# Splitting the feature load into eight half-width pieces rounded on VectorE, with the raw-ring, hi_ready and lo_ready counts rebased

A Trainium2 kernel in raw Bass, reviewed for correctness before it was run.

## The reference

~~~python
import numpy as np
import jax
import jax.numpy as jnp
def _softmax(x, axis=-1):
    return jax.nn.softmax(x, axis=axis)
def _gelu(x):
    return jax.nn.gelu(x, approximate=True)
def _silu(x):
    return jax.nn.silu(x)
def _sigmoid(x):
    return jax.nn.sigmoid(x)
def _layernorm(x, axis=-1, eps=1e-5):
    m = jnp.mean(x, axis=axis, keepdims=True)
    v = jnp.var(x, axis=axis, keepdims=True)
    return (x - m) / jnp.sqrt(v + eps)
def _scatter_add(tgt, idx, src, axis=0):
    return tgt.at[idx].add(src)
def _segment_sum(src, seg, n):
    return jax.ops.segment_sum(src, seg, n)
kernel_name = 'mk_adj_resnorm_d1_adj_128_79b7ce'
def setup_inputs(seed: int = 0):
    np.random.seed(seed)
    _w = jnp.asarray
    def _rec_inputs():
        import jax
        import jax.numpy as jnp
        _gk = jax.random.key(seed)
        x = -0.001003 + 1 * jax.random.normal(jax.random.fold_in(_gk, 1), (8192, 128), jnp.float32)
        _w = (1.0 + jnp.arange(8192, dtype=jnp.float32)) ** -0.5
        _w = _w / _w.mean()
        _pij = jnp.clip(0.000488281 * _w[:, None] * _w[None, :], 0.0, 1.0)
        _a = jax.random.uniform(jax.random.fold_in(_gk, 2), (8192, 8192)) < _pij
        _a = jnp.logical_or(_a, jnp.swapaxes(_a, -1, -2))
        _a = jnp.logical_or(_a, jnp.eye(8192, dtype=bool))
        _af = _a.astype(jnp.float32)
        _af = _af * jax.random.uniform(jax.random.fold_in(_gk, 3), (8192, 8192), jnp.float32, 0.05, 5.41998)
        adj = _af
        return x, adj
    x, adj = _rec_inputs()
    def _L0_gnn_setup():
        import jax, jax.numpy as jnp
        import numpy as np
        N = 12288
        F_IN = 128
        F_OUT = 128
        key = jax.random.key(seed)
        k1, k2, k3, k4, k5, k6, k7 = jax.random.split(key, 7)
        stdv = 1.0 / np.sqrt(F_OUT)
        return {'feats': jax.random.normal(k1, (N, F_IN), dtype=jnp.float32), 'node_adj': jax.random.normal(k2, (N, N), dtype=jnp.float32), 'edge_adj': jax.random.normal(k3, (N, N), dtype=jnp.float32), 'node_weight': jax.random.uniform(k4, (2 * F_IN, F_OUT), dtype=jnp.float32, minval=-stdv, maxval=stdv), 'node_bias': jax.random.uniform(k5, (F_OUT,), dtype=jnp.float32, minval=-stdv, maxval=stdv), 'edge_weight': jax.random.uniform(k6, (F_IN, F_OUT), dtype=jnp.float32, minval=-stdv, maxval=stdv), 'edge_bias': jax.random.uniform(k7, (F_OUT,), dtype=jnp.float32, minval=-stdv, maxval=stdv)}
    _L0_gnn_all = _L0_gnn_setup()
    _L0_gnn_in = {k: v for k, v in _L0_gnn_all.items() if k in ('node_weight', 'node_bias', 'edge_weight', 'edge_bias', )}
    del _L0_gnn_all
    return {
        "x": x,
        "adj": adj,
        "L0_gnn_node_weight": _L0_gnn_in["node_weight"],
        "L0_gnn_node_bias": _L0_gnn_in["node_bias"],
        "L0_gnn_edge_weight": _L0_gnn_in["edge_weight"],
        "L0_gnn_edge_bias": _L0_gnn_in["edge_bias"],
    }
def reference(x, adj, L0_gnn_node_weight, L0_gnn_node_bias, L0_gnn_edge_weight, L0_gnn_edge_bias):
    import jax
    import jax.numpy as jnp
    def _L0_gnn_ref(feats, node_adj, edge_adj, node_weight, node_bias, edge_weight, edge_bias):
        import jax, jax.numpy as jnp
        import numpy as np
        N = 12288
        F_IN = 128
        F_OUT = 128
        pos = (node_adj > 0).astype(feats.dtype)
        neg = (node_adj < 0).astype(feats.dtype)
        node_support = jnp.concatenate([pos @ feats, neg @ feats], axis=1)
        node_output = node_support @ node_weight + node_bias
        edge_support = edge_adj @ feats
        edge_output = edge_support @ edge_weight + edge_bias
        return jax.nn.relu(node_output) + edge_output
    x = _layernorm(x + _L0_gnn_ref(x, adj, adj, L0_gnn_node_weight, L0_gnn_node_bias, L0_gnn_edge_weight, L0_gnn_edge_bias), axis=-1)
    return x
_drawn_inputs = setup_inputs
def setup_inputs(seed=0):
    import zlib
    import numpy as np
    out = dict(_drawn_inputs(seed))
    spreads = {}
    factors = {'L0_gnn_node_bias': 6.535, 'L0_gnn_edge_bias': 4.537}
    for name, (base, spread) in spreads.items():
        noise = np.random.default_rng([zlib.crc32(name.encode()), seed]).standard_normal(out[name].shape)
        drawn = base * np.exp(spread * noise) if base else spread * noise
        out[name] = jnp.asarray(drawn.astype(out[name].dtype))
    for name, factor in factors.items():
        out[name] = (out[name] * factor).astype(out[name].dtype)
    return out
~~~

## The kernel before

This version passed the check below.

~~~python
from contextlib import ExitStack
import numpy as np
import concourse.bass as bass
from concourse import mybir
F32 = mybir.dt.float32
F32R = mybir.dt.float32r
BF16 = mybir.dt.bfloat16
I32 = mybir.dt.int32
ALU = mybir.AluOpType
ACT = mybir.ActivationFunctionType
AX = mybir.AxisListType
P = 128
COLS = 512
TILES = 4
WIDE = TILES * COLS
RAW_RING = 4
SPLIT_RING = 4
POS_RING = 2
EPS = 1e-5
NEG_SCALE = -(2.0 ** 64)
X_ROWS, X_BIASED, NODE_BIASED, NODE_ADDED, EDGE_ADDED, MEAN_VAR, RSTD, NORMED = range(1, 9)
EPI_STEPS = NORMED
X_LEAD = 2
PROJECT_AT, SUM_AT, STATS_AT, SQRT_AT, NORM_AT, STORE_AT = 1, 5, 6, 7, 8, 12
def adj_resnorm(nc, adj, x, w_node, b_node, w_edge, b_edge, out):
    BLOCKS, UNITS = adj.shape[0], adj.shape[1]
    F = w_edge.shape[0]
    SUBS = COLS // P
    X_LOADS = x.shape[1] // WIDE
    X_SPAN = UNITS // X_LOADS
    ROUNDS = UNITS // RAW_RING
    assert X_LOADS % RAW_RING == 0 and SUBS * F == COLS
    assert UNITS % RAW_RING == 0 and UNITS % SPLIT_RING == 0 and UNITS % POS_RING == 0
    with ExitStack() as stack:
        def sbuf(name, shape, dtype):
            return stack.enter_context(nc.sbuf_tensor(name, shape, dtype))
        def psum(name, shape, dtype):
            return stack.enter_context(nc.psum_tensor(name, shape, dtype))
        def semaphore(name):
            return stack.enter_context(nc.semaphore(name))
        x_hi = sbuf("x_hi", [P, x.shape[1]], F32R)
        x_lo = sbuf("x_lo", [P, x.shape[1]], F32R)
        raw = sbuf("raw", [P, RAW_RING, WIDE], F32)
        adj_hi = sbuf("adj_hi", [P, SPLIT_RING, WIDE], F32R)
        adj_lo = sbuf("adj_lo", [P, SPLIT_RING, WIDE], F32R)
        pos = sbuf("pos", [P, POS_RING, WIDE], F32R)
        neg = sbuf("neg", [P, WIDE], F32R)
        relu_out = sbuf("relu_out", [P, 2, WIDE], BF16)
        neg_sums = sbuf("neg_sums", [P, BLOCKS * UNITS], F32)
        neg_total = sbuf("neg_total", [P, 1], F32)
        ones = sbuf("ones", [P, 1], F32)
        none_negative = sbuf("none_negative", [1, 1], I32)
        pos_support = sbuf("pos_support", [P, COLS], F32)
        neg_support = sbuf("neg_support", [P, COLS], F32)
        edge_support = sbuf("edge_support", [P, COLS], F32)
        w_pos_sb = sbuf("w_pos_sb", [P, F], F32)
        w_neg_sb = sbuf("w_neg_sb", [P, F], F32)
        w_edge_sb = sbuf("w_edge_sb", [P, F], F32)
        b_node_sb = sbuf("b_node_sb", [P, F], F32)
        b_edge_sb = sbuf("b_edge_sb", [P, F], F32)
        eps_sb = sbuf("eps_sb", [P, 1], F32)
        x_rows = sbuf("x_rows", [P, SUBS, F], F32)
        summed = sbuf("summed", [P, SUBS, F], F32)
        normed = sbuf("normed", [P, SUBS, F], F32)
        stats = sbuf("stats", [P, SUBS, 6], F32)
        mean_var = sbuf("mean_var", [P, SUBS, 2], F32)
        std = sbuf("std", [P, SUBS], F32)
        rstd = sbuf("rstd", [P, SUBS], F32)
        pos_ps = psum("pos_ps", [P, COLS], F32)
        neg_ps = psum("neg_ps", [P, COLS], F32)
        edge_ps = psum("edge_ps", [P, COLS], F32)
        node_out_ps = psum("node_out_ps", [P, SUBS, F], F32)
        edge_out_ps = psum("edge_out_ps", [P, SUBS, F], F32)
        total_ps = psum("total_ps", [1, 1], F32)
        raw_loaded = [semaphore(f"raw_loaded_{slot}") for slot in range(RAW_RING)]
        weights_loaded = semaphore("weights_loaded")
        constants_set = semaphore("constants_set")
        hi_ready = semaphore("hi_ready")
        lo_ready = semaphore("lo_ready")
        pos_ready = semaphore("pos_ready")
        neg_ready = semaphore("neg_ready")
        pos_used = semaphore("pos_used")
        neg_used = semaphore("neg_used")
        split_used = semaphore("split_used")
        pos_evicted = semaphore("pos_evicted")
        neg_evicted = semaphore("neg_evicted")
        edge_evicted = semaphore("edge_evicted")
        node_projected = semaphore("node_projected")
        edge_projected = semaphore("edge_projected")
        epi_step = semaphore("epi_step")
        std_ready = semaphore("std_ready")
        stored = semaphore("stored")
        summed_up = semaphore("summed_up")
        total_ready = semaphore("total_ready")
        flag_ready = semaphore("flag_ready")
        block = stack.enter_context(nc.Block())
        opening = []
        for u in range(UNITS):
            if u == 0 or (u + X_LEAD) % X_SPAN == 0 and u + X_LEAD < UNITS:
                opening.append(("x", (u + X_LEAD) // X_SPAN))
            opening.append(("adj", u))
        def arrived(b, u):
            return b * (16 * ROUNDS) + 16 * (u // RAW_RING + 1 + X_LOADS // RAW_RING)
        def units(b, u):
            return b * UNITS + (u + 1)
        def split(b, u):
            return b * UNITS + (X_LOADS + u + 1)
        def step(b, s):
            return b * EPI_STEPS + s
        def tile(t):
            return slice(t * COLS, (t + 1) * COLS)
        def x_tile(xs, u, t):
            k = u * TILES + t
            return xs[:, k * F:(k + 1) * F]
        @block.sync
        def _(sp):
            def load_unit(b, src, u):
                sp.wait_ge(lo_ready, units(b, u))
                sp.dma_start(raw[:, u % RAW_RING], adj[src, u]).then_inc(raw_loaded[u % RAW_RING], 16)
            def store_block(b, dst):
                sp.wait_ge(epi_step, step(b, NORMED))
                sp.dma_start(out[dst], normed[:].rearrange("p s f -> p (s f)")).then_inc(stored, 16)
            for n, (what, i) in enumerate(opening):
                if n >= RAW_RING:
                    sp.wait_ge(lo_ready, n - RAW_RING + 1)
                src = adj[0, i] if what == "adj" else x[:, i * WIDE:(i + 1) * WIDE]
                sp.dma_start(raw[:, n % RAW_RING], src).then_inc(raw_loaded[n % RAW_RING], 16)
            with sp.Fori(1, BLOCKS) as b:
                for u in range(UNITS):
                    load_unit(b, b, u)
                    if u == STORE_AT:
                        store_block(b - 1, b - 1)
            store_block(BLOCKS - 1, BLOCKS - 1)
            sp.wait_ge(flag_ready, 1)
            with sp.If(sp.value_load(none_negative[0:1, 0:1]) == 0):
                with sp.Fori(BLOCKS, 2 * BLOCKS) as b:
                    for u in range(UNITS):
                        load_unit(b, b - BLOCKS, u)
                    store_block(b, b - BLOCKS)
                sp.wait_ge(stored, 2 * BLOCKS * 16)
            with sp.Else():
                sp.wait_ge(stored, BLOCKS * 16)
        @block.gpsimd
        def _(pool):
            pool.memset(eps_sb[:], EPS).then_inc(constants_set, 1)
            pool.memset(ones[:], 1.0).then_inc(constants_set, 1)
            pool.dma_start(w_pos_sb[:], w_node[0:F, :]).then_inc(weights_loaded, 16)
            pool.dma_start(w_neg_sb[:], w_node[F:2 * F, :]).then_inc(weights_loaded, 16)
            pool.dma_start(w_edge_sb[:], w_edge).then_inc(weights_loaded, 16)
            pool.dma_start(b_node_sb[:], b_node.partition_broadcast(P)).then_inc(weights_loaded, 16)
            pool.dma_start(b_edge_sb[:], b_edge.partition_broadcast(P)).then_inc(weights_loaded, 16)
        @block.scalar
        def _(act):
            def add_up_negatives(b, u, slot):
                act.activation(relu_out[:, u % 2], raw[:, slot], ACT.Relu, scale=NEG_SCALE,
                               accum_out=neg_sums[:, bass.ds(b * UNITS + u, 1)])
            def round_unit(u, slot):
                act.activation(adj_hi[:, u % SPLIT_RING], raw[:, slot], ACT.Copy).then_inc(hi_ready, 1)
            def evict_edge(b):
                act.wait_ge(split_used, units(b, UNITS - 1))
                act.activation(edge_support[:], edge_ps[:], ACT.Copy).then_inc(edge_evicted, 1)
            def sqrt_var(b):
                act.wait_ge(epi_step, step(b, MEAN_VAR))
                act.activation(std[:], mean_var[:, :, 1], ACT.Sqrt, bias=eps_sb[:]).then_inc(std_ready, 1)
            act.wait_ge(constants_set, 2)
            act.activation(std[:, 0:1], eps_sb[:], ACT.Sqrt)
            for n, (what, i) in enumerate(opening):
                act.wait_ge(raw_loaded[n % RAW_RING], 16 * (n // RAW_RING + 1))
                if what == "x":
                    act.activation(x_hi[:, i * WIDE:(i + 1) * WIDE], raw[:, n % RAW_RING], ACT.Copy).then_inc(hi_ready, 1)
                    continue
                if i >= 2:
                    act.wait_ge(hi_ready, n - 1)
                add_up_negatives(0, i, n % RAW_RING)
                if i >= SPLIT_RING:
                    act.wait_ge(split_used, units(0, i - SPLIT_RING))
                round_unit(i, n % RAW_RING)
            with act.Fori(1, BLOCKS) as b:
                for u in range(UNITS):
                    act.wait_ge(raw_loaded[u % RAW_RING], arrived(b, u))
                    act.wait_ge(hi_ready, split(b, u - 2))
                    add_up_negatives(b, u, u % RAW_RING)
                    if u == SPLIT_RING - 1:
                        evict_edge(b - 1)
                    act.wait_ge(split_used, units(b, u - SPLIT_RING))
                    round_unit(u, u % RAW_RING)
                    if u == SQRT_AT:
                        sqrt_var(b - 1)
            evict_edge(BLOCKS - 1)
            sqrt_var(BLOCKS - 1)
            act.wait_ge(flag_ready, 1)
            with act.If(act.value_load(none_negative[0:1, 0:1]) == 0):
                with act.Fori(BLOCKS, 2 * BLOCKS) as b:
                    for u in range(UNITS):
                        act.wait_ge(raw_loaded[u % RAW_RING], arrived(b, u))
                        act.wait_ge(split_used, units(b, u - SPLIT_RING))
                        round_unit(u, u % RAW_RING)
                    evict_edge(b)
                    sqrt_var(b)
        @block.vector
        def _(dve):
            def mask_positive(u, slot):
                dve.tensor_scalar(pos[:, u % POS_RING], raw[:, slot], 0.0, None, ALU.is_gt).then_inc(pos_ready, 1)
            def mask_negative(slot):
                dve.tensor_scalar(neg[:], raw[:, slot], 0.0, None, ALU.is_lt).then_inc(neg_ready, 1)
            def split_unit(u, slot):
                dve.tensor_tensor(adj_lo[:, u % SPLIT_RING], raw[:, slot],
                                  adj_hi[:, u % SPLIT_RING].bitcast(F32), ALU.subtract).then_inc(lo_ready, 1)
            def evict_pos(b):
                dve.wait_ge(pos_used, units(b, UNITS - 1))
                dve.tensor_copy(pos_support[:], pos_ps[:]).then_inc(pos_evicted, 1)
            def as_rows(xs, rows):
                return xs[:, bass.ds(rows * COLS, COLS)].bitcast(F32).rearrange("p (s f) -> p s f", f=F)
            def add_up(b, rows):
                dve.tensor_tensor(x_rows[:], as_rows(x_hi, rows), as_rows(x_lo, rows), ALU.add).then_inc(epi_step, 1)
                dve.wait_ge(epi_step, step(b, X_ROWS))
                dve.tensor_tensor(x_rows[:], x_rows[:], b_edge_sb[:].unsqueeze(1).broadcast_to([P, SUBS, F]),
                                  ALU.add).then_inc(epi_step, 1)
                dve.wait_ge(node_projected, b + 1)
                dve.tensor_tensor(summed[:], node_out_ps[:], b_node_sb[:].unsqueeze(1).broadcast_to([P, SUBS, F]),
                                  ALU.add).then_inc(epi_step, 1)
                dve.wait_ge(epi_step, step(b, NODE_BIASED))
                dve.scalar_tensor_tensor(summed[:], summed[:], 0.0, x_rows[:], ALU.max, ALU.add).then_inc(epi_step, 1)
                dve.wait_ge(epi_step, step(b, NODE_ADDED))
                dve.wait_ge(edge_projected, b + 1)
                dve.tensor_tensor(summed[:], summed[:], edge_out_ps[:], ALU.add).then_inc(epi_step, 1)
            def mean_and_var(b):
                dve.wait_ge(epi_step, step(b, EDGE_ADDED))
                for s in range(SUBS):
                    dve.bn_stats(stats[:, s], summed[:, s])
                dve.drain()
                for s in range(SUBS):
                    last = dve.bn_aggr(mean_var[:, s], stats[:, s])
                last.then_inc(epi_step, 1)
            def normalise(b):
                dve.wait_ge(std_ready, b + 1)
                dve.reciprocal(rstd[:], std[:]).then_inc(epi_step, 1)
                dve.wait_ge(epi_step, step(b, RSTD))
                for s in range(SUBS):
                    last = dve.tensor_scalar(normed[:, s], summed[:, s], mean_var[:, s, 0:1], rstd[:, s:s + 1],
                                             ALU.subtract, ALU.mult)
                last.then_inc(epi_step, 1)
            for n, (what, i) in enumerate(opening):
                slot = n % RAW_RING
                dve.wait_ge(raw_loaded[slot], 16 * (n // RAW_RING + 1))
                if what == "x":
                    dve.wait_ge(hi_ready, n + 1)
                    dve.tensor_tensor(x_lo[:, i * WIDE:(i + 1) * WIDE], raw[:, slot],
                                      x_hi[:, i * WIDE:(i + 1) * WIDE].bitcast(F32), ALU.subtract).then_inc(lo_ready, 1)
                    continue
                if i >= POS_RING:
                    dve.wait_ge(pos_used, units(0, i - POS_RING))
                mask_positive(i, slot)
                dve.wait_ge(hi_ready, n + 1)
                split_unit(i, slot)
            dve.wait_ge(weights_loaded, 5 * 16)
            with dve.Fori(1, BLOCKS) as b:
                for u in range(UNITS):
                    if u == POS_RING - 1:
                        evict_pos(b - 1)
                    dve.wait_ge(raw_loaded[u % RAW_RING], arrived(b, u))
                    dve.wait_ge(pos_used, units(b, u - POS_RING))
                    mask_positive(u, u % RAW_RING)
                    dve.wait_ge(hi_ready, split(b, u))
                    split_unit(u, u % RAW_RING)
                    if u == SUM_AT:
                        add_up(b - 1, b - 1)
                    if u == STATS_AT:
                        mean_and_var(b - 1)
                    if u == NORM_AT:
                        normalise(b - 1)
                dve.wait_ge(stored, b * 16)
            dve.wait_ge(hi_ready, split(BLOCKS - 1, UNITS - 1))
            dve.reduce_sum(neg_total[:], neg_sums[:], AX.X).then_inc(summed_up, 1)
            evict_pos(BLOCKS - 1)
            add_up(BLOCKS - 1, BLOCKS - 1)
            mean_and_var(BLOCKS - 1)
            normalise(BLOCKS - 1)
            dve.wait_ge(total_ready, 1)
            dve.tensor_scalar(none_negative[:], total_ps[:], 0.0, None, ALU.is_equal).then_inc(flag_ready, 1)
            dve.wait_ge(flag_ready, 1)
            with dve.If(dve.value_load(none_negative[0:1, 0:1]) == 0):
                with dve.Fori(BLOCKS, 2 * BLOCKS) as b:
                    for u in range(UNITS):
                        dve.wait_ge(raw_loaded[u % RAW_RING], arrived(b, u))
                        dve.wait_ge(pos_used, units(b, u - POS_RING))
                        mask_positive(u, u % RAW_RING)
                        mask_negative(u % RAW_RING)
                        dve.wait_ge(hi_ready, split(b, u))
                        split_unit(u, u % RAW_RING)
                        dve.wait_ge(neg_used, units(b - BLOCKS, u))
                    evict_pos(b)
                    dve.tensor_copy(neg_support[:], neg_ps[:]).then_inc(neg_evicted, 1)
                    dve.wait_ge(stored, b * 16)
                    add_up(b, b - BLOCKS)
                    mean_and_var(b)
                    normalise(b)
        @block.tensor
        def _(pe):
            def times_mask(mask, out_ps, u, used):
                for t in range(TILES):
                    first, last = (u, t) == (0, 0), (u, t) == (UNITS - 1, TILES - 1)
                    pe.matmul(out_ps[:], x_tile(x_hi, u, t), mask[:, tile(t)], start=first, stop=False)
                    mm = pe.matmul(out_ps[:], x_tile(x_lo, u, t), mask[:, tile(t)], start=False, stop=last)
                mm.then_inc(used, 1)
            def times_adj(u):
                hi, lo = adj_hi[:, u % SPLIT_RING], adj_lo[:, u % SPLIT_RING]
                for t in range(TILES):
                    first, last = (u, t) == (0, 0), (u, t) == (UNITS - 1, TILES - 1)
                    pe.matmul(edge_ps[:], x_tile(x_hi, u, t), hi[:, tile(t)], start=first, stop=False)
                    pe.matmul(edge_ps[:], x_tile(x_hi, u, t), lo[:, tile(t)], start=False, stop=False)
                    mm = pe.matmul(edge_ps[:], x_tile(x_lo, u, t), hi[:, tile(t)], start=False, stop=last)
                mm.then_inc(split_used, 1)
            def project(b, with_neg):
                pe.wait_ge(pos_evicted, b + 1)
                if with_neg:
                    pe.wait_ge(neg_evicted, b - (BLOCKS - 1))
                for s in range(SUBS):
                    rows = slice(s * P, (s + 1) * P)
                    mm = pe.matmul(node_out_ps[:, s], pos_support[:, rows], w_pos_sb[:], start=True, stop=not with_neg)
                    if with_neg:
                        mm = pe.matmul(node_out_ps[:, s], neg_support[:, rows], w_neg_sb[:], start=False, stop=True)
                mm.then_inc(node_projected, 1)
                pe.wait_ge(edge_evicted, b + 1)
                for s in range(SUBS):
                    rows = slice(s * P, (s + 1) * P)
                    mm = pe.matmul(edge_out_ps[:, s], edge_support[:, rows], w_edge_sb[:], start=True, stop=True)
                mm.then_inc(edge_projected, 1)
            for n, (what, u) in enumerate(opening):
                if what == "x":
                    pe.wait_ge(lo_ready, n + 1)
                    continue
                pe.wait_ge(pos_ready, units(0, u))
                times_mask(pos[:, u % POS_RING], pos_ps, u, pos_used)
                pe.wait_ge(lo_ready, n + 1)
                times_adj(u)
            pe.wait_ge(weights_loaded, 5 * 16)
            with pe.Fori(1, BLOCKS) as b:
                for u in range(UNITS):
                    if u == 0:
                        pe.wait_ge(pos_evicted, b)
                    pe.wait_ge(pos_ready, units(b, u))
                    times_mask(pos[:, u % POS_RING], pos_ps, u, pos_used)
                    if u == 0:
                        pe.wait_ge(edge_evicted, b)
                    pe.wait_ge(lo_ready, split(b, u))
                    times_adj(u)
                    if u == PROJECT_AT:
                        project(b - 1, False)
            pe.wait_ge(constants_set, 2)
            pe.wait_ge(summed_up, 1)
            pe.matmul(total_ps[:], neg_total[:], ones[:], start=True, stop=True).then_inc(total_ready, 1)
            project(BLOCKS - 1, False)
            pe.wait_ge(flag_ready, 1)
            with pe.If(pe.value_load(none_negative[0:1, 0:1]) == 0):
                with pe.Fori(BLOCKS, 2 * BLOCKS) as b:
                    for u in range(UNITS):
                        if u == 0:
                            pe.wait_ge(pos_evicted, b)
                        pe.wait_ge(pos_ready, units(b, u))
                        times_mask(pos[:, u % POS_RING], pos_ps, u, pos_used)
                        pe.wait_ge(neg_ready, units(b - BLOCKS, u))
                        times_mask(neg, neg_ps, u, neg_used)
                        if u == 0:
                            pe.wait_ge(edge_evicted, b)
                        pe.wait_ge(lo_ready, split(b, u))
                        times_adj(u)
                    project(b, True)
def kernel(x, adj, L0_gnn_node_weight, L0_gnn_node_bias, L0_gnn_edge_weight, L0_gnn_edge_bias):
    import concourse.bacc as bacc
    from concourse.bass_utils import run_bass_kernel_spmd
    N, F = x.shape
    blocks, units = N // COLS, N // (TILES * P)
    arrays = {
        "adj": np.ascontiguousarray(
            np.asarray(adj).reshape(blocks, COLS, units, TILES, P).transpose(0, 2, 4, 3, 1)
        ).reshape(blocks, units, P, WIDE),
        "x": np.ascontiguousarray(np.asarray(x).reshape(N // P, P, F).transpose(1, 0, 2)).reshape(P, N // P * F),
        "w_node": np.ascontiguousarray(L0_gnn_node_weight),
        "b_node": np.ascontiguousarray(L0_gnn_node_bias),
        "w_edge": np.ascontiguousarray(L0_gnn_edge_weight),
        "b_edge": np.ascontiguousarray(L0_gnn_edge_bias),
    }
    nc = bacc.Bacc("TRN2", target_bir_lowering=False, num_devices=1)
    args = [nc.dram_tensor(n, a.shape, F32, kind="ExternalInput").ap() for n, a in arrays.items()]
    out = nc.dram_tensor("out", (blocks, P, COLS // P * F), F32, kind="ExternalOutput").ap()
    adj_resnorm(nc, *args, out)
    result = run_bass_kernel_spmd(nc, [arrays], core_ids=[0]).results[0]["out"]
    return np.ascontiguousarray(result.reshape(blocks, P, COLS // P, F).transpose(0, 2, 1, 3)).reshape(N, F)
~~~

## The change

The change shortens the start of the kernel by loading `x` in eight pieces of `X_WIDE` = 1024 columns instead of four of 2048, each after the first arriving one unit before it is needed. VectorE now makes both the rounded part `x_hi` and the residue `x_lo`, so ScalarE handles only adjacency units. `hi_ready` therefore counts adjacency units alone, `lo_ready` still counts every entry of the raw ring, and a new semaphore `x_rounded` orders VectorE's rounding before its own subtraction.

~~~diff
--- before.py
+++ after.py
@@ -12,22 +12,23 @@
 P = 128
 COLS = 512
 TILES = 4
 WIDE = TILES * COLS
+X_WIDE = WIDE // 2
 RAW_RING = 4
 SPLIT_RING = 4
 POS_RING = 2
 EPS = 1e-5
 NEG_SCALE = -(2.0 ** 64)
 X_ROWS, X_BIASED, NODE_BIASED, NODE_ADDED, EDGE_ADDED, MEAN_VAR, RSTD, NORMED = range(1, 9)
 EPI_STEPS = NORMED
-X_LEAD = 2
+X_LEAD = 1
 PROJECT_AT, SUM_AT, STATS_AT, SQRT_AT, NORM_AT, STORE_AT = 1, 5, 6, 7, 8, 12
 def adj_resnorm(nc, adj, x, w_node, b_node, w_edge, b_edge, out):
     BLOCKS, UNITS = adj.shape[0], adj.shape[1]
     F = w_edge.shape[0]
     SUBS = COLS // P
-    X_LOADS = x.shape[1] // WIDE
+    X_LOADS = x.shape[1] // X_WIDE
     X_SPAN = UNITS // X_LOADS
     ROUNDS = UNITS // RAW_RING
     assert X_LOADS % RAW_RING == 0 and SUBS * F == COLS
     assert UNITS % RAW_RING == 0 and UNITS % SPLIT_RING == 0 and UNITS % POS_RING == 0
@@ -74,8 +75,9 @@
         total_ps = psum("total_ps", [1, 1], F32)
         raw_loaded = [semaphore(f"raw_loaded_{slot}") for slot in range(RAW_RING)]
         weights_loaded = semaphore("weights_loaded")
         constants_set = semaphore("constants_set")
+        x_rounded = semaphore("x_rounded")
         hi_ready = semaphore("hi_ready")
         lo_ready = semaphore("lo_ready")
         pos_ready = semaphore("pos_ready")
         neg_ready = semaphore("neg_ready")
@@ -114,18 +116,19 @@
             return xs[:, k * F:(k + 1) * F]
         @block.sync
         def _(sp):
             def load_unit(b, src, u):
-                sp.wait_ge(lo_ready, units(b, u))
+                sp.wait_ge(lo_ready, split(b, u - RAW_RING))
                 sp.dma_start(raw[:, u % RAW_RING], adj[src, u]).then_inc(raw_loaded[u % RAW_RING], 16)
             def store_block(b, dst):
                 sp.wait_ge(epi_step, step(b, NORMED))
                 sp.dma_start(out[dst], normed[:].rearrange("p s f -> p (s f)")).then_inc(stored, 16)
             for n, (what, i) in enumerate(opening):
                 if n >= RAW_RING:
                     sp.wait_ge(lo_ready, n - RAW_RING + 1)
-                src = adj[0, i] if what == "adj" else x[:, i * WIDE:(i + 1) * WIDE]
-                sp.dma_start(raw[:, n % RAW_RING], src).then_inc(raw_loaded[n % RAW_RING], 16)
+                src, dst = (adj[0, i], raw[:, n % RAW_RING]) if what == "adj" else (
+                    x[:, i * X_WIDE:(i + 1) * X_WIDE], raw[:, n % RAW_RING, 0:X_WIDE])
+                sp.dma_start(dst, src).then_inc(raw_loaded[n % RAW_RING], 16)
             with sp.Fori(1, BLOCKS) as b:
                 for u in range(UNITS):
                     load_unit(b, b, u)
                     if u == STORE_AT:
@@ -164,22 +167,21 @@
                 act.activation(std[:], mean_var[:, :, 1], ACT.Sqrt, bias=eps_sb[:]).then_inc(std_ready, 1)
             act.wait_ge(constants_set, 2)
             act.activation(std[:, 0:1], eps_sb[:], ACT.Sqrt)
             for n, (what, i) in enumerate(opening):
+                if what == "x":
+                    continue
                 act.wait_ge(raw_loaded[n % RAW_RING], 16 * (n // RAW_RING + 1))
-                if what == "x":
-                    act.activation(x_hi[:, i * WIDE:(i + 1) * WIDE], raw[:, n % RAW_RING], ACT.Copy).then_inc(hi_ready, 1)
-                    continue
                 if i >= 2:
-                    act.wait_ge(hi_ready, n - 1)
+                    act.wait_ge(hi_ready, units(0, i - 2))
                 add_up_negatives(0, i, n % RAW_RING)
                 if i >= SPLIT_RING:
                     act.wait_ge(split_used, units(0, i - SPLIT_RING))
                 round_unit(i, n % RAW_RING)
             with act.Fori(1, BLOCKS) as b:
                 for u in range(UNITS):
                     act.wait_ge(raw_loaded[u % RAW_RING], arrived(b, u))
-                    act.wait_ge(hi_ready, split(b, u - 2))
+                    act.wait_ge(hi_ready, units(b, u - 2))
                     add_up_negatives(b, u, u % RAW_RING)
                     if u == SPLIT_RING - 1:
                         evict_edge(b - 1)
                     act.wait_ge(split_used, units(b, u - SPLIT_RING))
@@ -243,16 +245,17 @@
             for n, (what, i) in enumerate(opening):
                 slot = n % RAW_RING
                 dve.wait_ge(raw_loaded[slot], 16 * (n // RAW_RING + 1))
                 if what == "x":
-                    dve.wait_ge(hi_ready, n + 1)
-                    dve.tensor_tensor(x_lo[:, i * WIDE:(i + 1) * WIDE], raw[:, slot],
-                                      x_hi[:, i * WIDE:(i + 1) * WIDE].bitcast(F32), ALU.subtract).then_inc(lo_ready, 1)
+                    cols, loaded = slice(i * X_WIDE, (i + 1) * X_WIDE), raw[:, slot, 0:X_WIDE]
+                    dve.tensor_copy(x_hi[:, cols], loaded).then_inc(x_rounded, 1)
+                    dve.wait_ge(x_rounded, i + 1)
+                    dve.tensor_tensor(x_lo[:, cols], loaded, x_hi[:, cols].bitcast(F32), ALU.subtract).then_inc(lo_ready, 1)
                     continue
                 if i >= POS_RING:
                     dve.wait_ge(pos_used, units(0, i - POS_RING))
                 mask_positive(i, slot)
-                dve.wait_ge(hi_ready, n + 1)
+                dve.wait_ge(hi_ready, units(0, i))
                 split_unit(i, slot)
             dve.wait_ge(weights_loaded, 5 * 16)
             with dve.Fori(1, BLOCKS) as b:
                 for u in range(UNITS):
@@ -260,18 +263,18 @@
                         evict_pos(b - 1)
                     dve.wait_ge(raw_loaded[u % RAW_RING], arrived(b, u))
                     dve.wait_ge(pos_used, units(b, u - POS_RING))
                     mask_positive(u, u % RAW_RING)
-                    dve.wait_ge(hi_ready, split(b, u))
+                    dve.wait_ge(hi_ready, units(b, u))
                     split_unit(u, u % RAW_RING)
                     if u == SUM_AT:
                         add_up(b - 1, b - 1)
                     if u == STATS_AT:
                         mean_and_var(b - 1)
                     if u == NORM_AT:
                         normalise(b - 1)
                 dve.wait_ge(stored, b * 16)
-            dve.wait_ge(hi_ready, split(BLOCKS - 1, UNITS - 1))
+            dve.wait_ge(hi_ready, units(BLOCKS - 1, UNITS - 1))
             dve.reduce_sum(neg_total[:], neg_sums[:], AX.X).then_inc(summed_up, 1)
             evict_pos(BLOCKS - 1)
             add_up(BLOCKS - 1, BLOCKS - 1)
             mean_and_var(BLOCKS - 1)
@@ -285,9 +288,9 @@
                         dve.wait_ge(raw_loaded[u % RAW_RING], arrived(b, u))
                         dve.wait_ge(pos_used, units(b, u - POS_RING))
                         mask_positive(u, u % RAW_RING)
                         mask_negative(u % RAW_RING)
-                        dve.wait_ge(hi_ready, split(b, u))
+                        dve.wait_ge(hi_ready, units(b, u))
                         split_unit(u, u % RAW_RING)
                         dve.wait_ge(neg_used, units(b - BLOCKS, u))
                     evict_pos(b)
                     dve.tensor_copy(neg_support[:], neg_ps[:]).then_inc(neg_evicted, 1)
~~~

## The check

The check is the build for the chip, then a run in the instruction-level simulator with its race detector on. The run must end, and the outputs must be finite and agree with the reference within bounds. The ways it can end:

A. it passes
B. a data race: two accesses to the same memory (SBUF, PSUM or DRAM) that nothing orders, a PSUM bank conflict among them
C. a semaphore race: a wait that different increments can meet, or an increment or clear that is not ordered with a wait and can change what the wait sees
D. deadlock or hang: instructions wait on each other for ever, whether the build finds the cycle, the simulator stops, or the run times out
E. NaN or inf turns up in an output or on the way
F. wrong values: finite, but they differ from the reference by more than the check allows
G. a read of memory that was never written or still holds another tile's data, or an access out of bounds
H. the build refuses the kernel: no space, an operand or instruction that the hardware rules do not allow, or a check of the builder such as low-precision accumulation
I. the chip stops the program with an error

## The review, before the run

Shapes first. `x` is [128, 8192] and `adj` is [16, 16, 128, 2048]. That gives `X_LOADS` = 8, `X_SPAN` = 2, `ROUNDS` = 4, and the asserts hold.

**Opening order.** With `X_LEAD` = 1 the x pieces come at u = 0, 1, 3, 5, 7, 9, 11 and 13, with indices 0 to 7. The list is x0 a0 x1 a1 a2 x2 a3 a4 … x7 a13 a14 a15, 24 entries in all. Unit u reads columns 512u to 512u+511, which lie in piece u//2. Unit 2 needs x1, which stands before a1, and unit 14 needs x7, which stands before a13. At each x entry the PE executes `pe.wait_ge(lo_ready, n + 1)`, so no matmul reads an unwritten column.

**`raw` ring.** 24 is a multiple of 4, so the loop's `u % RAW_RING` continues the opening's `n % RAW_RING`.
- Each slot has received 6 loads, or 96, when the opening ends. `arrived(1, 0)` is 64 + 16·3 = 112, the seventh.
- For b = 1, u = 0 the previous occupant is entry 20, finished at `lo_ready` 21. `split(1, -4)` is 16 + 8 − 3 = 21. The old `units(b, u)` would have given 17 and been too early, and the diff replaces it.
- `lo_ready` for an adjacency unit follows VectorE's wait on `hi_ready`. It therefore covers ScalarE's Relu and Copy as well as both VectorE reads.
- For an x entry only VectorE reads the slot, and `lo_ready` comes after both of its reads. ScalarE skipping that wait is safe, because the next DMA on the slot is issued only after the earlier one was consumed.
- An x load fills only columns 0:1024, and only `raw[:, slot, 0:X_WIDE]` is read back. The next adjacency load fills the whole slot.

**`hi_ready`.** Only `round_unit` increments it now, so its value after (b, u) is 16b + u + 1 = `units(b, u)`. All its waits were rebased: two in ScalarE, and four in VectorE (opening, main loop, before `reduce_sum`, rare branch). The negative offset at u = 0 has the same form as `units(b, u - SPLIT_RING)`, already in use.

**`relu_out` and `adj_hi`.** Relu i waits for `units(0, i - 2)`, the completion of round i−2. Relu i−2 precedes that round on the same engine, so the two-slot scratch is safe. This is the distance the main loop already used. `adj_hi` and `adj_lo` remain guarded by `split_used`.

**`x_hi`.** `dve.tensor_copy(x_hi[:, cols], loaded).then_inc(x_rounded, 1)` is followed by `dve.wait_ge(x_rounded, i + 1)`. The same-engine read after write is therefore ordered, and the count matches the piece index. PE sees `x_hi` through `lo_ready`, which is incremented after that wait. `add_up` reads it much later, after the same chain.

**`lo_ready` at PE.** `split(b, u)` = 16b + 8 + u + 1 equals the 8 x pieces plus all units so far.

**Deadlock.** At an x entry VectorE waits only for the DMA and for its own copy. SP waits for entry n−4, ScalarE for PE unit i−4, VectorE for PE unit i−2, and PE for earlier or current entries. Every dependency leads back to earlier work. The extra semaphore makes 25, against the 256 on the core, of which some are reserved, and the SBUF tensors are unchanged.

**Numerics.** The place that deserves the least trust is rounding to `F32R` by `tensor_copy` instead of a ScalarE Copy. VectorE already writes `F32R` in `mask_positive` and `split_unit`, and a copy with a cast is an ordinary VectorE operation. `x_lo` is computed from the stored `x_hi` through `bitcast(F32)`, so the pair is self-consistent whichever way the engine rounds. If the copy left the value unrounded, `x_lo` would be zero and the product would have single-pass accuracy, which is a small loss before a layer norm.

The rare branch is not taken, since `adj` has no negative entries; its counts were rebased as well.

Chances: A 91, B 2, C 1, D 1, E 0.5, F 2.5, G 0.5, H 1, I 0.5.

Forecast: A

## The result

The version passed the check.

## Which parts matter

Each of these was run through the same check:

- the change without its part at lines 118 to 127 (from `sp.wait_ge(lo_ready, units(b, u))`) of the kernel before: was refused by the build ("IndexError: slice (Some(8192), Some(10240), None) for dimension 1 is out of range [0, 8192] for [128, 8192] /   line 389, in kernel: adj_resnorm(nc, *args, out) /   line 117, in adj_resnorm: @block.sync")
- the change without its part at lines 247 to 254 (from `dve.wait_ge(hi_ready, n + 1)`) of the kernel before: was refused by the build ("IndexError: slice (Some(8192), Some(10240), None) for dimension 1 is out of range [0, 8192] for [128, 8192] /   line 389, in kernel: adj_resnorm(nc, *args, out) /   line 202, in adj_resnorm: @block.vector")
- the change without its part at lines 264 to 289 (from `dve.wait_ge(hi_ready, split(b, u))`) of the kernel before: deadlocked ("DeadlockException: Deadlock detected! / simulate(): machine quiescent with 6 timeline(s) still parked — deadlock: /   core 0 I-2879: parked on SemWait { wait: SyncWait { sync_type: semaphore, id: 96, ant_name: Some("barrier_Pool_Activation_PE_DVE_SP_gather"), wait_mode: sem_ge_imm, wait_value: Some(4), wait_reg: None }, receive_overhead_ns: 8 }")

## Why

**What passed.** The run ended with the race detector silent and the output within bounds. Most of the change rests on counts: `X_LOADS` went from 4 to 8 while `RAW_RING` stayed 4, and `hi_ready` stopped counting x entries.

**The raw ring after the opening.** The opening has 24 entries, and entry 20 is x7, in slot 0. The load for b = 1, u = 0 goes into the same slot behind `sp.wait_ge(lo_ready, split(b, u - RAW_RING))`, which is 16 + 8 − 4 + 1 = 21, so entry 20 is finished. The old `units(b, u)` gives 17. It was equal to the new form only while `X_LOADS` was 4. At 17 the load could follow entry 20 into its slot and its semaphore before VectorE had read it (not run by itself).

**`hi_ready`.** Only `round_unit` raises it, so after unit (b, u) it is 16b + u + 1 = `units(b, u)`. The run without the part at lines 264 to 289 shows what a kept `split` does. In code order VectorE's wait stands before `split_unit`, which raises `lo_ready`.
- At b = 1, u = 0 VectorE waits for 25. `lo_ready` stays at 24.
- SP can load units 0 to 3, since unit 3 needs 24, and then waits for 25 before unit 4.
- ScalarE rounds those four units, which brings `hi_ready` to 20, and then waits for unit 4.

So VectorE waits for ScalarE, ScalarE for SP, and SP for VectorE. The tool reports a deadlock but names only a barrier wait; this trip is counted from the code.

The opening's old `n - 1` in ScalarE would also have stuck. For a2, n = 4, it asks for 3 when ScalarE itself has raised only 2 (not run).

**`x_hi` to `x_lo`.** Both are now made by VectorE. `dve.wait_ge(x_rounded, i + 1)` orders the copy before the subtraction. The Trainium skill, "VectorE: DVE Perf Modes", says the pipeline drain does not make a same-engine read after write safe and that a semaphore does. PE reads both after `lo_ready`, which rises after that wait. Dropping the wait would have left a same-engine race (not run).

**Order of the x pieces.** At u = 0 the index is `(u + X_LEAD) // X_SPAN` = 1 // 2 = 0. Had `X_LEAD` stayed 2 with `X_SPAN` = 2, it would be 1, and x0 would never be loaded (not run). Piece u // 2 always stands before unit u, and PE waits at each x entry.

**The scratch.** Relu i waits for `units(0, i - 2)`, the round after Relu i − 2 on the same engine, so `relu_out` is free.

**What is not settled.** The other two runs with a part left out stopped at the build on the slice 8192 to 10240, because piece 4 was still cut at `WIDE`. They prove that the slices must change together, and nothing about the new threshold in `load_unit` or the `x_rounded` wait that lay in the same parts. The second pass over the blocks is not taken with these inputs, since `adj` has no negative entries, so its counts rest on reading. No run separates the effect of rounding on VectorE from rounding on ScalarE.

## On a chip

A simulator pass does not show how a chip's VectorE copy rounds into `F32R`, nor what accuracy the two-part product then has; nothing shown settles that. The ring's completion counts are on firmer ground: the Trainium skill, "DMA: Bandwidth & Descriptors", warns of two DMAs in flight on one semaphore, and the code keeps one per slot semaphore. No timing was shown, so whether the opening is faster is open.

## The review in hindsight

The forecast was right. The step that decided it was working the counts with numbers at the joint between the opening and the loop: 21 against the old 17 for the `raw` slot, and `units(b, u)` as the exact value of `hi_ready`. It then counted every rebased wait, four in VectorE among them. The run without three of these deadlocked, which confirms that this was the right place to count.

It also listed the units at which the eight x pieces come, with their indices, so a missing x piece would have shown, and it named `x_rounded` as the order between the copy and the subtraction.

One flaw is real. The sentence "If the copy left the value unrounded, `x_lo` would be zero and the product would have single-pass accuracy, which is a small loss before a layer norm" is supported only in part: that `x_lo` would be zero follows from the subtraction, but no line or run gives the accuracy of an `F32R` product or measures that loss. The forecast did not need it: for the copy itself the review also pointed to VectorE already writing `F32R`, in lines that had passed.

## What to carry to other kernels

When a prologue puts more entries through a ring, recompute every threshold after it; one that was right only because two constants were equal, here `X_LOADS` and `RAW_RING`, can go wrong without any change to its own line. When an engine stops raising a semaphore for some entries, find every wait on that semaphore: one kept at the old base can ask for a count its own ring prevents, as counted above for the run that deadlocked. When a producer moves onto its consumer's engine, check what orders the read after write, here a semaphore wait; the Trainium skill's VectorE page says that the pipeline drain does not. A part left out that stops at the build proves nothing about the waits in the same part.
